# Separate fill schedules for each engine, with the LSTM step and the expert second product split into schedulable parts

A Trainium2 kernel in raw Bass, reviewed for correctness before it was run.

## The reference

~~~python
import numpy as np
import jax
import jax.numpy as jnp
def _softmax(x, axis=-1):
    return jax.nn.softmax(x, axis=axis)
def _gelu(x):
    return jax.nn.gelu(x, approximate=True)
def _silu(x):
    return jax.nn.silu(x)
def _sigmoid(x):
    return jax.nn.sigmoid(x)
def _layernorm(x, axis=-1, eps=1e-05):
    m = jnp.mean(x, axis=axis, keepdims=True)
    v = jnp.var(x, axis=axis, keepdims=True)
    return (x - m) / jnp.sqrt(v + eps)
def _scatter_add(tgt, idx, src, axis=0):
    return tgt.at[idx].add(src)
def _segment_sum(src, seg, n):
    return jax.ops.segment_sum(src, seg, n)
kernel_name = 'mk_adj_ffn_d1_adj_r2_0e735d'
def setup_inputs(seed: int=0):
    np.random.seed(seed)
    _w = jnp.asarray
    def _rec_inputs():
        import jax
        import jax.numpy as jnp
        _gk = jax.random.key(seed)
        x = -0.000125 + 0.9999 * jax.random.normal(jax.random.fold_in(_gk, 1), (32, 256, 128), jnp.float32)
        _a = jax.random.bernoulli(jax.random.fold_in(_gk, 2), 0.0078125, (256, 256))
        _a = jnp.logical_or(_a, jnp.swapaxes(_a, -1, -2))
        _a = jnp.logical_or(_a, jnp.eye(256, dtype=bool))
        _af = _a.astype(jnp.float32)
        _af = _af * jax.random.uniform(jax.random.fold_in(_gk, 3), (256, 256), jnp.float32, 0.05, 0.000488281)
        adj = _af
        return (x, adj)
    x, adj = _rec_inputs()
    def _L0_gnn_setup():
        import jax, jax.numpy as jnp
        import numpy as np
        B, T, D, H = (64, 1024, 128, 128)
        MAX_SKIP = 4
        def _lstm_last(Wih, Whh, bih, bhh, xs):
            N, _, Hd = xs.shape
            bias = bih + bhh
            def step(carry, x_t):
                h, c = carry
                g = x_t @ Wih.T + h @ Whh.T + bias
                i, f, gg, o = jnp.split(g, 4, axis=-1)
                c = jax.nn.sigmoid(f) * c + jax.nn.sigmoid(i) * jnp.tanh(gg)
                h = jax.nn.sigmoid(o) * jnp.tanh(c)
                return ((h, c), None)
            init = (jnp.zeros((N, Hd), xs.dtype), jnp.zeros((N, Hd), xs.dtype))
            (h_last, _), _ = jax.lax.scan(step, init, jnp.swapaxes(xs, 0, 1))
            return h_last
        key = jax.random.key(seed)
        ks = jax.random.split(key, 8)
        s = 0.05
        x = jax.random.normal(ks[0], (B, T, D), jnp.float32)
        adj = jax.random.uniform(ks[1], (T, T), jnp.float32) / T
        Wg0 = jax.random.normal(ks[2], (D, H), jnp.float32) * s
        bg0 = jnp.zeros((H,), jnp.float32)
        Wg1 = jax.random.normal(ks[3], (H, H), jnp.float32) * s
        bg1 = jnp.zeros((H,), jnp.float32)
        Wih = jax.random.normal(ks[4], (MAX_SKIP, 4 * H, H), jnp.float32) * s
        Whh = jax.random.normal(ks[5], (MAX_SKIP, 4 * H, H), jnp.float32) * s
        bih = jax.random.normal(ks[6], (MAX_SKIP, 4 * H), jnp.float32) * s
        bhh = jax.random.normal(ks[7], (MAX_SKIP, 4 * H), jnp.float32) * s
        return dict(x=x, adj=adj, Wg0=Wg0, bg0=bg0, Wg1=Wg1, bg1=bg1, Wih=Wih, Whh=Whh, bih=bih, bhh=bhh)
    _L0_gnn_all = _L0_gnn_setup()
    _L0_gnn_in = {k: v for k, v in _L0_gnn_all.items() if k in ('Wg0', 'bg0', 'Wg1', 'bg1', 'Wih', 'Whh', 'bih', 'bhh')}
    del _L0_gnn_all
    def _L0_ffn_setup():
        import jax, jax.numpy as jnp
        import numpy as np
        B, K, D = (256, 16, 128)
        E = 32
        H = int(D * 0.25)
        key = jax.random.key(seed)
        ks = jax.random.split(key, 7)
        d_rs = D ** (-0.5)
        h_rs = H ** (-0.5)
        x = jax.random.normal(ks[0], (B, K, D), dtype=jnp.float32)
        router_w = jax.random.uniform(ks[1], (E, D), jnp.float32, -d_rs, d_rs)
        router_b = jax.random.uniform(ks[2], (E,), jnp.float32, -d_rs, d_rs)
        W1 = jax.random.uniform(ks[3], (E, D, H), jnp.float32, -h_rs, h_rs)
        b1 = jax.random.uniform(ks[4], (E, H), jnp.float32, -h_rs, h_rs)
        W2 = jax.random.uniform(ks[5], (E, H, D), jnp.float32, -d_rs, d_rs)
        b2 = jax.random.uniform(ks[6], (E, D), jnp.float32, -d_rs, d_rs)
        return {'x': x, 'router_w': router_w, 'router_b': router_b, 'W1': W1, 'b1': b1, 'W2': W2, 'b2': b2}
    _L0_ffn_all = _L0_ffn_setup()
    _L0_ffn_in = {k: v for k, v in _L0_ffn_all.items() if k in ('router_w', 'router_b', 'W1', 'b1', 'W2', 'b2')}
    del _L0_ffn_all
    return {'x': x, 'adj': adj, 'L0_gnn_Wg0': _L0_gnn_in['Wg0'], 'L0_gnn_bg0': _L0_gnn_in['bg0'], 'L0_gnn_Wg1': _L0_gnn_in['Wg1'], 'L0_gnn_bg1': _L0_gnn_in['bg1'], 'L0_gnn_Wih': _L0_gnn_in['Wih'], 'L0_gnn_Whh': _L0_gnn_in['Whh'], 'L0_gnn_bih': _L0_gnn_in['bih'], 'L0_gnn_bhh': _L0_gnn_in['bhh'], 'L0_ffn_router_w': _L0_ffn_in['router_w'], 'L0_ffn_router_b': _L0_ffn_in['router_b'], 'L0_ffn_W1': _L0_ffn_in['W1'], 'L0_ffn_b1': _L0_ffn_in['b1'], 'L0_ffn_W2': _L0_ffn_in['W2'], 'L0_ffn_b2': _L0_ffn_in['b2']}
def reference(x, adj, L0_gnn_Wg0, L0_gnn_bg0, L0_gnn_Wg1, L0_gnn_bg1, L0_gnn_Wih, L0_gnn_Whh, L0_gnn_bih, L0_gnn_bhh, L0_ffn_router_w, L0_ffn_router_b, L0_ffn_W1, L0_ffn_b1, L0_ffn_W2, L0_ffn_b2):
    import jax
    import jax.numpy as jnp
    def _L0_gnn_ref(x, adj, Wg0, bg0, Wg1, bg1, Wih, Whh, bih, bhh):
        import jax, jax.numpy as jnp
        import numpy as np
        B, T, D, H = (64, 1024, 128, 128)
        MAX_SKIP = 4
        def _lstm_last(Wih, Whh, bih, bhh, xs):
            N, _, Hd = xs.shape
            bias = bih + bhh
            def step(carry, x_t):
                h, c = carry
                g = x_t @ Wih.T + h @ Whh.T + bias
                i, f, gg, o = jnp.split(g, 4, axis=-1)
                c = jax.nn.sigmoid(f) * c + jax.nn.sigmoid(i) * jnp.tanh(gg)
                h = jax.nn.sigmoid(o) * jnp.tanh(c)
                return ((h, c), None)
            init = (jnp.zeros((N, Hd), xs.dtype), jnp.zeros((N, Hd), xs.dtype))
            (h_last, _), _ = jax.lax.scan(step, init, jnp.swapaxes(xs, 0, 1))
            return h_last
        h = jax.nn.relu(jnp.einsum('ts,bsh->bth', adj, x @ Wg0 + bg0))
        h = jax.nn.relu(jnp.einsum('ts,bsh->bth', adj, h @ Wg1 + bg1))
        Bv, Tv, Hd = h.shape
        for p in range(1, MAX_SKIP + 1):
            nw = Tv // p
            wins = h[:, :nw * p, :].reshape(Bv * nw, p, Hd)
            last = _lstm_last(Wih[p - 1], Whh[p - 1], bih[p - 1], bhh[p - 1], wins)
            idx = jnp.arange(nw) * p + (p - 1)
            h = h.at[:, idx, :].set(last.reshape(Bv, nw, Hd))
        return h
    def _L0_ffn_ref(x, router_w, router_b, W1, b1, W2, b2):
        import jax, jax.numpy as jnp
        import numpy as np
        B, K, D = (256, 16, 128)
        E = 32
        H = int(D * 0.25)
        xf = x.reshape(-1, D)
        logits = xf @ router_w.T + router_b
        idx = jnp.argmax(logits, axis=-1)
        w1t = jnp.take(W1, idx, axis=0)
        h = jnp.einsum('nd,ndh->nh', xf, w1t) + jnp.take(b1, idx, axis=0)
        h = jax.nn.relu(h)
        w2t = jnp.take(W2, idx, axis=0)
        out = jnp.einsum('nh,nhd->nd', h, w2t) + jnp.take(b2, idx, axis=0)
        out = jax.nn.relu(out)
        return out.reshape(x.shape)
    x = x + _L0_gnn_ref(_layernorm(x, axis=-1), adj, L0_gnn_Wg0, L0_gnn_bg0, L0_gnn_Wg1, L0_gnn_bg1, L0_gnn_Wih, L0_gnn_Whh, L0_gnn_bih, L0_gnn_bhh)
    x = x + _L0_ffn_ref(_layernorm(x, axis=-1), L0_ffn_router_w, L0_ffn_router_b, L0_ffn_W1, L0_ffn_b1, L0_ffn_W2, L0_ffn_b2)
    return x
_drawn_inputs = setup_inputs
def setup_inputs(seed=0):
    import zlib
    import numpy as np
    out = dict(_drawn_inputs(seed))
    spreads = {'L0_gnn_bg0': (0.0, 0.8), 'L0_gnn_bg1': (0.0, 0.8)}
    factors = {'adj': 8.0,
     'L0_gnn_Wg0': 8.0,
     'L0_gnn_Wg1': 8.0,
     'L0_gnn_Wih': 5.205,
     'L0_gnn_Whh': 5.102,
     'L0_ffn_b1': 4.087}
    for name, (base, spread) in spreads.items():
        noise = np.random.default_rng([zlib.crc32(name.encode()), seed]).standard_normal(out[name].shape)
        drawn = base * np.exp(spread * noise) if base else spread * noise
        out[name] = jnp.asarray(drawn.astype(out[name].dtype))
    for name, factor in factors.items():
        out[name] = (out[name] * factor).astype(out[name].dtype)
    return out
~~~

## The kernel before

This version passed the check below.

Parts that the change does not touch are left out, as marked.

~~~python
from contextlib import ExitStack
import concourse.bass as bass
from concourse import mybir
F32 = mybir.dt.float32
F32R = mybir.dt.float32r
BF16 = mybir.dt.bfloat16
ALU = mybir.AluOpType
ACT = mybir.ActivationFunctionType
AX = mybir.AxisListType
P = 128
GB = 4
HALF = 512
EPS = 1e-5
UNPICKED = -1e30
I_, F_, G_, O_ = 0, 1, 2, 3
def lstm_steps(max_p):
    steps = [(1, 0, 0), (1, 0, 1)]
    for p in range(2, max_p + 1):
        steps += [(p, s, None) for s in range(p)]
    return steps
def gates_of(s):
    return (I_, G_, O_) if s == 0 else (I_, G_, F_, O_)
STEPS = lstm_steps(4)
NSTEP = len(STEPS)
TILE = {}
for _n, (_p, _s, _c) in enumerate(STEPS):
    for _q in gates_of(_s):
        TILE[_n, _q] = len(TILE)
NTILE = len(TILE)
def tile_before(n, gate):
    for m in range(n - 1, -1, -1):
        if (m, gate) in TILE:
            return 0, TILE[m, gate]
    return 1, max(t for (m, q), t in TILE.items() if q == gate)
STAGE_GROUP = {"G": 1, "A": -1, "B": -1, "T": -2}
FILL = [
    "T:m1 A:t G:s T:m2",
    "T:m3 A:n T:m4 G:c T:m5",
    "T:m6 A:x G:f T:m7",
    "A:l T:f G:y0 A:o T:e B:t G:y1 A:m0",
    "A:m1 B:n G:w0",
    "A:m2 B:x A:m3",
    "A:m4 G:w1 B:l A:m5",
    "G:z0 A:m6 B:o",
    "A:m7 G:z1",
    "A:f G:a0 A:e",
    "G:a1 B:m0",
]
FILL = [[(u[0], u.replace(":", "")[1:]) for u in slot.split()] for slot in FILL]
_ORDER = [u[0] for slot in FILL for u in slot if u[0] in "TB"]
assert _ORDER == sorted(_ORDER, reverse=True)
NEQ = 8
GNN_UNITS = ["y0", "y1", "w0", "w1", "z0", "z1", "a0", "a1"]
EXP_UNITS = ["t", "x", "l", "o"] + [f"m{k}" for k in range(NEQ)] + ["e"]
UNIT = {"G": {u: n for n, u in enumerate(GNN_UNITS)}}
UNIT["A"] = UNIT["B"] = UNIT["T"] = {u: n for n, u in enumerate(EXP_UNITS)}
NGNN, NEXP = len(GNN_UNITS), len(EXP_UNITS)
def bank_of(stage, unit):
    return 1 + int(unit[1]) % 2 if unit[0] == "m" else 0
FLAT = [(st, u) for slot in FILL for st, u in slot if u in UNIT[st]]
def bank_before(stage, unit, present):
    at = FLAT.index((stage, unit))
    for back in range(3):
        for st, u in reversed(FLAT[:at] if back == 0 else FLAT):
            if bank_of(st, u) == bank_of(stage, unit) and present(st, back):
                return st, u, back
    return None
SETUP = ["adj", "bm0", "wg0", "wg1", "bias"] + [f"ih{p}" for p in range(4)] + \
        [f"hh{p}" for p in range(1, 4)] + ["router", "w1", "w2", "b2"]
SETUP_AT = {name: n + 1 for n, name in enumerate(SETUP)}
SETUP_PE = ["adj", "bm0", "bias"] + [f"ih{p}" for p in range(4)] + [f"hh{p}" for p in range(1, 4)]
SETUP_PE_AT = {name: n + 1 for n, name in enumerate(SETUP_PE)}
SETUP_ACT = ["adj", "wg0", "wg1"] + [f"ih{p}" for p in range(4)] + [f"hh{p}" for p in range(1, 4)] + \
            ["router", "w1", "w2"]
SETUP_ACT_AT = {name: n + 1 for n, name in enumerate(SETUP_ACT)}
def gnn_lstm_moe(nc, x, adj, Wg0, bg0, Wg1, bg1, Wih, Whh, bih, bhh, router_w, router_b, W1, b1, W2, b2, out):
    B, T, D = x.shape
    NG = B // GB
    TOK = GB * T
    KT = T // P
    TILES = TOK // P
    E, _, HE = W1.shape
    EQ = E * HE // P
    EPT = P // HE
    MP = Wih.shape[0]
    assert D == P and KT == 2 and TILES == 8 and EQ == 8 and MP == 4 and TOK == 2 * HALF and E == 32
    ctx = ExitStack()
    with ctx:
        def sb(name, shape, dt=F32):
            return ctx.enter_context(nc.sbuf_tensor(name, shape, dt))
        def sem(name):
            return ctx.enter_context(nc.semaphore(name))
# ... lines 93 to 99 left out
        w1_hi, w1_lo = (sb(f"w1_{v}", [P, E * HE], F32R) for v in ("hi", "lo"))
        w2_hi, w2_lo = (sb(f"w2_{v}", [P, EQ, P], F32R) for v in ("hi", "lo"))
        rT_hi, rT_lo = (sb(f"rT_{v}", [P, E], F32R) for v in ("hi", "lo"))
        wg_raw = sb("wg_raw", [P, 2, P])
# ... lines 104 to 124 left out
        HT = TILES // 2
# ... lines 126 to 166 left out
        gate_ps = [ctx.enter_context(nc.psum_tensor(f"gate_ps{q}", [P, HALF], F32)) for q in range(4)]
        fill_ps = [ctx.enter_context(nc.psum_tensor(f"fill_ps{q}", [P, HALF], F32)) for q in range(3)]
        acc_ps = ctx.enter_context(nc.psum_tensor("acc_ps", [P, HALF], F32))
# ... lines 170 to 195 left out
        out_v = out.rearrange("(n b) (k s) d -> n s (b k) d", b=GB, s=P)
        def columns(n):
            p, s, chunk = STEPS[n]
            return HALF if p == 1 else (T // p) * GB
        def tokens(hi_or_lo, n, last=False):
            p, s, chunk = STEPS[n]
            if p == 1:
                v = hi_or_lo if last is False else hi_or_lo[:, :, :].rearrange("p t b -> p (t b)")
                return v[:, chunk * HALF:(chunk + 1) * HALF]
            a = p - 1 if last else s
            return hi_or_lo[:, a:a + p * (T // p - 1) + 1:p, :]
        def as_tokens(flat, n):
            return flat if STEPS[n][0] == 1 else flat.rearrange("p (t b) -> p t b", b=GB)
        def is_last(n):
            p, s, _ = STEPS[n]
            return s == p - 1
        def wait(eng, s, g, per_group, value):
            if isinstance(g, int):
                if per_group * g + value > 0:
                    eng.wait_ge(s, per_group * g + value)
            else:
                eng.wait_ge(s, g * per_group + value)
        def per_group(stage):
            return NGNN if stage == "G" else NEXP
        def is_ready(eng, stage, g, unit):
            wait(eng, ready[stage], g, per_group(stage), UNIT[stage][unit] + 1)
        def is_drained(eng, stage, g, unit):
            wait(eng, drained[stage], g, per_group(stage), UNIT[stage][unit] + 1)
        def x2_is_taken(eng, g):
            if not (isinstance(g, int) and g < 0):
                is_drained(eng, "A", g, "t")
                is_drained(eng, "B", g, "t")
        def exists(stage, i):
            return not isinstance(i, int) or 0 <= i + STAGE_GROUP[stage] < NG
        def bank_is_free(eng, i, stage, unit):
            at = bank_before(stage, unit, lambda st, back: exists(st, i - back))
            if at is not None:
                st, u, back = at
                is_drained(eng, st, i - back + STAGE_GROUP[st], u)
        def fill(slot, i, do):
            for stage, unit in FILL[slot]:
                if exists(stage, i):
                    do(i, stage, i + STAGE_GROUP[stage], unit)
        def half_of(stage):
            return 0 if stage == "A" else 1
        block = ctx.enter_context(nc.Block())
        def run(eng, body):
            for i in range(-1, 3):
                body(i)
            with eng.Fori(3, NG - 1) as i:
                body(i)
            for i in range(NG - 1, NG + 2):
                body(i)
        def has_lstm(i):
            return not isinstance(i, int) or 0 <= i < NG
        @block.sync
        def _(sp):
# ... lines 253 to 268 left out
            for dst, src in loads:
                sp.dma_start(dst, src).then_inc(w_loaded, 16)
            assert len(loads) == N_LOADS
            def body(i):
                if exists("G", i) and not (isinstance(i, int) and i == -1):
                    wait(sp, ln1_read, i + 1, 1, 0)
                    sp.dma_start(x_nat[:, :, :], x_v[i + 1]).then_inc(xnat_loaded, 16)
# ... lines 276 to 280 left out
        def _(pool):
# ... lines 282 to 285 left out
            nc.gpsimd.iota(rank[:, :], pattern=[[-1, E]], base=E, channel_multiplier=0,
                           allow_small_or_imprecise_dtypes=True).then_inc(const_made, 1)
            pool.wait_ge(const_made, 5)
            for m in (ident, ident16):
                nc.gpsimd.affine_select(out=m[:, :], in_=m[:, :], compare_op=ALU.not_equal, fill=1.0, base=0,
                                        pattern=[[-1, P]], channel_multiplier=1).then_inc(const_made, 1)
            def power(g, ve, rs, a, b, var, rstd):
                wait(pool, var, g, 1, 1)
                nc.gpsimd.tensor_tensor(rs[:, a:b], ve[:, a:b], half_neg[:, a:b], ALU.pow).then_inc(rstd, 1)
            def unit(i, stage, g, u):
                if (stage, u) == ("G", "s"):
                    power(g, ve1, rs1, 0, TILES, ln1_var, ln1_rstd)
                elif (stage, u) == ("G", "f"):
                    wait(pool, ln1_hi, g, 1, 1)
                    nc.gpsimd.tensor_tensor(xn_lo[:, :, :], xn[:, :, :], xn_hi[:, :, :].bitcast(F32), ALU.subtract)\
                        .then_inc(xn_ready, 1)
                elif stage in "AB" and u == "t":
                    a = half_of(stage) * HT
                    power(g, ve2, rs2, a, a + HT, ln2_var[stage], ln2_rstd[stage])
                elif stage in "ABT" and u == "e":
                    is_drained(pool, stage, g, "e")
                    a = half_of(stage) * HT
                    pool.dma_start(out_v[g][:, a:a + HT, :], obuf[:, a:a + HT, :]).then_inc(stored[stage], 16)
            def whole_h(g):
                wait(pool, h_lo_ready, g, NSTEP, NSTEP)
                if not (isinstance(g, int) and g == 0):
                    is_ready(pool, "A", g - 1, "t")
                    is_ready(pool, "B", g - 1, "t")
# ... lines 314 to 316 left out
            def selector():
                pool.wait_ge(b1_split, 1)
                pool.wait_ge(xn_ready, 1)
                for r in range(3):
                    if r > 0:
                        pool.wait_ge(b1_sel_made, r)
                    src = b1_part[E * r:E * r + E, r, :].unsqueeze(1).to_broadcast([E, E, HE])
                    nc.gpsimd.affine_select(
                        out=b1_sel[E * r:E * r + E, :, :, :].rearrange("p q e h -> p (q e) h"), in_=src,
                        compare_op=ALU.is_equal, fill=UNPICKED if r == 0 else 0.0, base=0,
                        pattern=[[-1, E], [0, HE]], channel_multiplier=1).then_inc(b1_sel_made, 1)
                pool.wait_ge(b1_sel_made, 3)
            def body(i):
                for n in range(NSTEP):
                    fill(n, i, unit)
                if has_lstm(i):
                    whole_h(i)
                if isinstance(i, int) and i == -1:
                    selector()
            run(pool, body)
            for stage in "AB":
                pool.wait_ge(stored[stage], 16 * NG)
        @block.tensor
        def _(pe):
            def three(o, w_hi, w_lo, r_hi, r_lo, start, stop):
                nc.tensor.matmul(o, w_hi, r_hi, start=start, stop=False)
                nc.tensor.matmul(o, w_lo, r_hi, start=False, stop=False)
                return nc.tensor.matmul(o, w_hi, r_lo, start=False, stop=stop)
            pe.wait_ge(const_made, 7)
            pe.wait_ge(adj_loaded, 16)
            for k in range(KT):
                for t in range(KT):
                    mm = nc.tensor.transpose(fill_ps[0][:, k * T + t * P:k * T + t * P + P],
                                             adj_raw[:, t, k * P:k * P + P], ident[:, :])
            mm.then_inc(setup_pe, 1)
            pe.wait_ge(setup_done, SETUP_AT["adj"])
            for k in range(KT):
                nc.tensor.matmul(fill_ps[1][:, 0:T], ones_r[:, :], adjT_hi[:, k, :], start=(k == 0), stop=False)
                mm = nc.tensor.matmul(fill_ps[1][:, 0:T], ones_r[:, :], adjT_lo[:, k, :], start=False, stop=(k == KT - 1))
            mm.then_inc(setup_pe, 1)
            pe.wait_ge(w_loaded, 16 * N_LOADS)
            pe.wait_ge(dve_tmp, 1)
            nc.tensor.transpose(fill_ps[2][:, 0:E], r_raw[:, :], ident[0:E, 0:E])
            nc.tensor.transpose(fill_ps[2][:, E:E + 4 * MP], bsum[:, :], ident[0:4 * MP, 0:4 * MP])\
                .then_inc(setup_pe, 1)
            for n, name in enumerate(SETUP_PE[3:]):
                raw, p = (wih_raw, int(name[2])) if name[0] == "i" else (whh_raw, int(name[2]))
                if n >= 4:
                    pe.wait_ge(setup_done, SETUP_AT[SETUP_PE[3 + n - 4]])
                for q in range(4):
                    mm = nc.tensor.transpose(gate_ps[n % 4][:, q * P:q * P + P], raw[:, 4 * p + q, :], ident[:, :])
                mm.then_inc(setup_pe, 1)
            def gnn(i, g, unit):
                kind, u = unit[0], int(unit[1])
                bank_is_free(pe, i, "G", unit)
                if kind == "y":
# ... lines 373 to 388 left out
                else:
                    is_drained(pe, "G", g, f"z{u}")
                    for bb in range(2):
                        o = fill_ps[0][:, bb * T:bb * T + T]
                        for k in range(KT):
                            c = slice((bb * KT + k) * P, (bb * KT + k) * P + P)
                            mm = three(o, yz_hi[:, u, c], yz_lo[:, u, c], adjT_hi[:, k, :], adjT_lo[:, k, :],
                                       k == 0, k == KT - 1)
                mm.then_inc(ready["G"], 1)
            def gates_x(g, n):
                p, s, _ = STEPS[n]
                N = columns(n)
                if p == 1:
                    is_drained(pe, "G", g, "a1")
                    r_hi, r_lo = tokens(hin_hi, n), tokens(hin_lo, n)
                else:
                    r_hi, r_lo = tokens(hb_hi, n), tokens(hb_lo, n)
                    if s == 0:
                        wait(pe, h_lo_ready, g, NSTEP, n)
                for q in gates_of(s):
                    back, t = tile_before(n, q)
                    wait(pe, gate_done, g, NTILE, t + 1 - back * NTILE)
                    c = slice(q * P, q * P + P)
                    mm = three(as_tokens(gate_ps[q][:, 0:N], n), wih_hi[:, p - 1, c], wih_lo[:, p - 1, c],
                               r_hi, r_lo, True, s == 0)
                    if s == 0:
                        mm.then_inc(gate_ready, 1)
            def gates_h(g, n):
                p, s, _ = STEPS[n]
                N = columns(n)
                wait(pe, h_hi_ready, g, NSTEP, n)
                for q in gates_of(s):
                    c = slice(q * P, q * P + P)
                    nc.tensor.matmul(gate_ps[q][:, 0:N], whh_hi[:, p - 2, c], hs_hi[:, 0:N], start=False, stop=False)
                    nc.tensor.matmul(gate_ps[q][:, 0:N], whh_lo[:, p - 2, c], hs_hi[:, 0:N], start=False, stop=False)
                wait(pe, h_lo_ready, g, NSTEP, n)
                for q in gates_of(s):
                    nc.tensor.matmul(gate_ps[q][:, 0:N], whh_hi[:, p - 2, q * P:q * P + P], hs_lo[:, 0:N],
                                     start=False, stop=True).then_inc(gate_ready, 1)
            def second_product(stage, g, q):
                if q == 0:
                    if stage == "A":
                        if not (isinstance(g, int) and g == 0):
                            wait(pe, orel_ready["B"], g, 1, 0)
                    else:
                        wait(pe, orel_ready["A"], g, 1, 1)
                is_drained(pe, stage, g, f"m{q}")
                return three(acc_ps[:, :], w2_hi[:, q, :], w2_lo[:, q, :], hm_hi[:, q % 2, :], hm_lo[:, q % 2, :],
                             q == 0, False).then_inc(w2_used[stage], 1)
            def expert(i, stage, g, unit):
                if unit == "n":
                    return
                h = half_of(stage)
                o = fill_ps[bank_of(stage, unit)]
                c = slice(h * HALF, h * HALF + HALF)
                if unit == "f":
                    second_product(stage, g, EQ - 1)
                    nc.tensor.matmul(acc_ps[:, :], b2_sel[:, :], ohT[:, c], start=False, stop=True)\
                        .then_inc(acc_ready[stage], 1)
                    return
                bank_is_free(pe, i, stage, unit)
                if unit == "t":
                    wait(pe, hfull_ready, g, 1, 1)
                    cols = hfull[:, :, :].rearrange("p b t -> p (b t)")
                    for j in range(HT):
                        at = (HT * h + j) * P
                        mm = nc.tensor.transpose(o[:, j * P:j * P + P], cols[:, at:at + P], ident[:, :])
                elif unit == "x":
                    wait(pe, xn2_ready[stage], g, 1, 1)
                    for j in range(HT):
                        mm = nc.tensor.transpose(o[:, j * P:j * P + P], xn2[:, HT * h + j, :], ident[:, :])
                elif unit == "l":
                    is_drained(pe, stage, g, "x")
                    for j in range(HT):
                        t = slice(h * HALF + j * P, h * HALF + j * P + P)
                        mm = three(o[:, j * E:j * E + E], xT_hi[:, t], xT_lo[:, t], rT_hi[:, :], rT_lo[:, :], True, True)
                elif unit == "o":
                    wait(pe, oh_step[stage], g, 7, 7)
                    o16 = o[:, :].bitcast(BF16)
                    for j in range(HT):
                        mm = nc.tensor.transpose(o16[0:3 * E, j * P:j * P + P], oh3[:, HT * h + j, :], ident16[:, :])
                elif unit[0] == "m":
                    q = int(unit[1])
                    if q == 0:
                        is_drained(pe, stage, g, "o")
                    nc.tensor.matmul(o[:, :], b1_sel[:, q, :, :].rearrange("p e h -> p (e h)"), ohT[:, c],
                                     start=True, stop=False)
                    mm = three(o[:, :], w1_hi[:, q * P:q * P + P], w1_lo[:, q * P:q * P + P], xT_hi[:, c], xT_lo[:, c],
                               False, True)
                else:
                    wait(pe, orel_ready[stage], g, 1, 1)
                    for j in range(HT):
                        mm = nc.tensor.transpose(o[:, j * P:j * P + P], orel[:, j * P:j * P + P], ident[:, :])
                mm.then_inc(ready[stage], 1)
                if unit[0] == "m" and unit != "m0":
                    second_product(stage, g, int(unit[1]) - 1)
            def unit(i, stage, g, u):
                if stage != "G":
                    expert(i, stage, g, u)
                elif u in UNIT["G"]:
                    gnn(i, g, u)
            pe.wait_ge(setup_done, SETUP_AT["wg1"])
            def body(i):
                for n in range(NSTEP):
                    if has_lstm(i):
                        if STEPS[n][1] == 0:
                            gates_x(i, n)
                        else:
                            gates_h(i, n)
                        if n + 1 < NSTEP and STEPS[n + 1][1] > 0:
                            gates_x(i, n + 1)
                    fill(n, i, unit)
                if isinstance(i, int) and i == -1:
                    pe.wait_ge(setup_done, SETUP_AT["b2"])
                    pe.wait_ge(b1_sel_made, 3)
            run(pe, body)
        @block.scalar
        def _(act):
            def hi_of(dst, src):
                return nc.scalar.copy(dst, src)
            act.wait_ge(setup_pe, SETUP_PE_AT["adj"])
# ... lines 510 to 513 left out
            for n, name in enumerate(SETUP_PE[3:]):
                act.wait_ge(setup_pe, SETUP_PE_AT[name])
                dst = wih_hi[:, n, :] if n < 4 else whh_hi[:, n - 4, :]
                hi_of(dst, gate_ps[n % 4][:, :]).then_inc(setup_hi, 1)
            act.wait_ge(setup_pe, SETUP_PE_AT["bias"])
            hi_of(rT_hi[:, :], fill_ps[2][:, 0:E]).then_inc(setup_hi, 1)
            hi_of(w1_hi[:, :], w1_raw).then_inc(setup_hi, 1)
            hi_of(w2_hi[:, :, :], w2_raw[:, :, :]).then_inc(setup_hi, 1)
            def gnn(g, unit):
                if unit == "s":
                    return
                if unit == "c":
                    if not (isinstance(g, int) and g == 0):
                        is_drained(act, "G", g - 1, "y1")
                    wait(act, ln1_shift, g, 1, 1)
                    for j in range(TILES):
                        a = nc.scalar.activation(xn[:, j, :], x_nat[:, j, :], ACT.Identity, bias=mrs1[:, j:j + 1],
                                                 scale=rs1[:, j:j + 1])
                    a.then_inc(ln1_read, 1)
                    return
                if unit == "f":
                    wait(act, ln1_read, g, 1, 1)
                    hi_of(xn_hi[:, :, :], xn[:, :, :]).then_inc(ln1_hi, 1)
                    return
                kind, u, n = unit[0], int(unit[1]), UNIT["G"][unit]
                if kind in "wz":
                    wait(act, gnn_biased, g, 4, n - 1)
# ... lines 541 to 543 left out
                        a = hi_of(yz_hi[:, u, :], gf[:, u, :])
                else:
                    is_ready(act, "G", g, unit)
                    if kind == "y":
                        a = hi_of(yz_hi[:, u, :], fill_ps[0][:, :])
                    else:
                        o = hin_hi[:, :].rearrange("p (t b) -> p b t", b=GB)[:, 2 * u:2 * u + 2, :]
                        a = nc.scalar.activation(o, fill_ps[0][:, :].rearrange("p (b t) -> p b t", b=2), ACT.Relu)
                a.then_inc(gnn_hi, 1)
            def lstm(g, n):
                p, s, _ = STEPS[n]
                N = columns(n)
                if n == 0:
                    wait(act, h_hi_ready, g, NSTEP, 0)
                for q in gates_of(s):
                    wait(act, gate_ready, g, NTILE, TILE[n, q] + 1)
                    nc.scalar.activation(gact[:, n % 2, q, 0:N], gate_ps[q][:, 0:N], ACT.Tanh if q == G_ else ACT.Sigmoid,
                                         bias=gbias[:, 4 * (p - 1) + q:4 * (p - 1) + q + 1]).then_inc(gate_done, 1)
                wait(act, cell_ready, g, NSTEP, n + 1)
                nc.scalar.activation(tc[:, 0:N], cell[:, 0:N], ACT.Tanh).then_inc(tanh_ready, 1)
            def expert(stage, g, unit):
                h = half_of(stage)
                c = slice(h * HALF, h * HALF + HALF)
                o = fill_ps[bank_of(stage, unit)]
                if unit == "x":
                    is_ready(act, stage, g, unit)
                    hi_of(xT_hi[:, c], o[:, :]).then_inc(xT_hi_ready[stage], 1)
                elif unit == "o":
                    is_ready(act, stage, g, unit)
                    nc.scalar.copy(ohT[:, c], o[:, :].bitcast(BF16)[0:3 * E, 0:HALF]).then_inc(drained[stage], 1)
                elif unit[0] == "m":
                    q = int(unit[1])
                    if q > 1:
                        wait(act, w2_used[stage], g, EQ, q - 1)
                    is_ready(act, stage, g, unit)
                    nc.scalar.activation(hm_hi[:, q % 2, :], o[:, :], ACT.Relu).then_inc(hm_hi_ready[stage], 1)
                elif unit == "f":
                    wait(act, acc_ready[stage], g, 1, 1)
                    nc.scalar.activation(orel[:, :], acc_ps[:, :], ACT.Relu).then_inc(orel_ready[stage], 1)
            def unit(i, stage, g, u):
                if stage == "G":
                    gnn(g, u)
                else:
                    expert(stage, g, u)
            def body(i):
                for n in range(NSTEP):
                    if has_lstm(i):
                        lstm(i, n)
                    fill(n, i, unit)
                if isinstance(i, int) and i == -1:
                    act.wait_ge(setup_done, SETUP_AT["bias"])
            run(act, body)
        @block.vector
        def _(dve):
            links = [0]
            def link(ins):
                links[0] += 1
                ins.then_inc(dve_tmp, 1)
                dve.wait_ge(dve_tmp, links[0])
            def lo_of(dst, src, hi, op0=ALU.max, scalar=None):
                if scalar is None:
                    return nc.vector.tensor_tensor(dst, src, hi.bitcast(F32), ALU.subtract)
                return nc.vector.scalar_tensor_tensor(out=dst, in0=src, scalar=scalar, in1=hi.bitcast(F32), op0=op0,
                                                      op1=ALU.subtract)
            def statistics(g, src, st, mv, ve, a, b, stat, aggr, var):
                for j in range(a, b):
                    last = nc.vector.bn_stats(st[:, j, :], src[:, j, :])
                last.then_inc(stat, 1)
                wait(dve, stat, g, 1, 1)
                nc.vector.memset(pause[:, :], 0.0)
                for j in range(a, b):
                    last = nc.vector.bn_aggr(mv[:, j, :], st[:, j, :])
                last.then_inc(aggr, 1)
                wait(dve, aggr, g, 1, 1)
                nc.vector.tensor_scalar(ve[:, a:b], mv[:, a:b, 1], EPS, None, ALU.add).then_inc(var, 1)
            def gnn(g, unit):
                if unit == "f":
                    return
                if unit == "c":
                    wait(dve, ln1_rstd, g, 1, 1)
                    nc.vector.scalar_tensor_tensor(out=mrs1[:, :], in0=mv1[:, :, 0], scalar=-1.0, in1=rs1[:, :],
                                                   op0=ALU.mult, op1=ALU.mult).then_inc(ln1_shift, 1)
                    return
                if unit == "s":
# ... lines 628 to 630 left out
                    return
                kind, u, n = unit[0], int(unit[1]), UNIT["G"][unit]
                o = fill_ps[0]
                if kind in "wz":
# ... lines 635 to 646 left out
                        a = lo_of(yz_lo[:, u, :], gf[:, u, :], yz_hi[:, u, :])
                else:
                    wait(dve, gnn_hi, g, NGNN, n + 1)
                    if kind == "y":
                        a = lo_of(yz_lo[:, u, :], o[:, :], yz_hi[:, u, :])
                    else:
                        tb = lambda v: v[:, :].rearrange("p (t b) -> p b t", b=GB)[:, 2 * u:2 * u + 2, :]
                        a = lo_of(tb(hin_lo), o[:, :].rearrange("p (b t) -> p b t", b=2), tb(hin_hi), scalar=0.0)
                a.then_inc(drained["G"], 1)
            def lstm(g, n):
                p, s, _ = STEPS[n]
                N = columns(n)
                gate = lambda q: gact[:, n % 2, q, 0:N]
                done = lambda q: wait(dve, gate_done, g, NTILE, TILE[n, q] + 1)
                done(G_)
                if s == 0:
                    nc.vector.tensor_tensor(cell[:, 0:N], gate(I_), gate(G_), ALU.mult).then_inc(cell_ready, 1)
                else:
                    nc.vector.tensor_tensor(ig[:, 0:N], gate(I_), gate(G_), ALU.mult).then_inc(prod_ready, 1)
                    done(F_)
                    nc.vector.tensor_tensor(fc[:, 0:N], gate(F_), cell[:, 0:N], ALU.mult).then_inc(prod_ready, 1)
                    later = [m for m in range(NSTEP) if STEPS[m][1] > 0]
                    wait(dve, prod_ready, g, 2 * len(later), 2 * later.index(n) + 2)
                    nc.vector.tensor_tensor(cell[:, 0:N], ig[:, 0:N], fc[:, 0:N], ALU.add).then_inc(cell_ready, 1)
                done(O_)
                wait(dve, tanh_ready, g, NSTEP, n + 1)
                if n == 0:
                    wait(dve, hfull_ready, g, 1, 0)
                nc.vector.tensor_tensor(hf[:, 0:N], gate(O_), tc[:, 0:N], ALU.mult).then_inc(hf_ready, 1)
                wait(dve, hf_ready, g, NSTEP, n + 1)
                if is_last(n):
                    hi, lo = tokens(hb_hi, n, last=True), tokens(hb_lo, n, last=True)
                    src = as_tokens(hf[:, 0:N], n)
                else:
                    hi, lo, src = hs_hi[:, 0:N], hs_lo[:, 0:N], hf[:, 0:N]
                nc.vector.tensor_copy(hi, src).then_inc(h_hi_ready, 1)
                wait(dve, h_hi_ready, g, NSTEP, n + 1)
                lo_of(lo, src, hi).then_inc(h_lo_ready, 1)
            def expert(stage, g, unit):
                h = half_of(stage)
                a, b = h * HT, h * HT + HT
                c = slice(h * HALF, h * HALF + HALF)
                o = fill_ps[bank_of(stage, unit)]
                by_tile = o[:, :].rearrange("p (a b) -> p a b", b=P)
                if unit == "t":
# ... lines 692 to 695 left out
                    statistics(g, x2, st2, mv2, ve2, a, b, ln2_stat[stage], ln2_aggr[stage], ln2_var[stage])
                elif unit == "n":
                    wait(dve, ln2_rstd[stage], g, 1, 1)
                    for j in range(a, b):
                        last = nc.vector.tensor_scalar(xn2[:, j, :], x2[:, j, :], mv2[:, j, 0:1], rs2[:, j:j + 1],
                                                       ALU.subtract, ALU.mult)
                    last.then_inc(xn2_ready[stage], 1)
                elif unit == "x":
                    wait(dve, xT_hi_ready[stage], g, 1, 1)
                    lo_of(xT_lo[:, c], o[:, :], xT_hi[:, c]).then_inc(drained[stage], 1)
                elif unit == "l":
                    is_ready(dve, stage, g, unit)
                    full = [P, HT, E]
                    L, C, M, X = lg[:, a:b, :], cand[:, a:b, :], lmax[:, a:b, :], best[:, a:b, :]
# ... lines 710 to 724 left out
                elif unit[0] == "m":
                    q = int(unit[1])
                    wait(dve, hm_hi_ready[stage], g, EQ, q + 1)
                    lo_of(hm_lo[:, q % 2, :], o[:, :], hm_hi[:, q % 2, :], scalar=0.0).then_inc(drained[stage], 1)
                elif unit == "e":
                    is_ready(dve, stage, g, unit)
                    wait(dve, stored[stage], g, 16, 0)
                    nc.vector.tensor_tensor(obuf[:, a:b, :], by_tile, x2[:, a:b, :], ALU.add).then_inc(drained[stage], 1)
            def unit(i, stage, g, u):
                if stage == "G":
                    gnn(g, u)
                else:
                    expert(stage, g, u)
# ... lines 738 to 742 left out
            dve.wait_ge(setup_pe, SETUP_PE_AT["bm0"])
            nc.vector.tensor_scalar(bm0[:, :], fill_ps[1][:, 0:T], bg0col[:, 0:1], None, ALU.mult).then_inc(setup_done, 1)
            for n in range(2):
                dve.wait_ge(setup_hi, SETUP_ACT_AT[f"wg{n}"])
# ... lines 747 to 754 left out
            lo_of(rT_lo[:, :], fill_ps[2][:, 0:E], rT_hi[:, :]).then_inc(setup_done, 1)
            dve.wait_ge(setup_hi, SETUP_ACT_AT["w1"])
            lo_of(w1_lo[:, :], w1_raw, w1_hi[:, :]).then_inc(setup_done, 1)
            dve.wait_ge(setup_hi, SETUP_ACT_AT["w2"])
            lo_of(w2_lo[:, :, :], w2_raw[:, :, :], w2_hi[:, :, :]).then_inc(setup_done, 1)
            for raw, rest, part in ((b1_raw, b1_rest, b1_part), (b2_raw, b2_rest, b2_part)):
                src = raw[:, :]
                for r in range(3):
                    link(nc.vector.tensor_copy(part[:, r, :], src))
                    if r < 2:
                        link(nc.vector.tensor_tensor(rest[:, r, :], src, part[:, r, :], ALU.subtract))
                        src = rest[:, r, :]
                if raw is b1_raw:
                    nc.vector.engine_nop().then_inc(b1_split, 1)
            for r in range(3):
                a = nc.vector.tensor_copy(b2_sel[E * r:E * r + E, :], b2_part[E * r:E * r + E, r, :])
            a.then_inc(setup_done, 1)
            def body(i):
                for n in range(NSTEP):
                    if has_lstm(i):
                        lstm(i, n)
                    fill(n, i, unit)
            run(dve, body)
N_LOADS = 18
_INS = ["x", "adj", "L0_gnn_Wg0", "L0_gnn_bg0", "L0_gnn_Wg1", "L0_gnn_bg1", "L0_gnn_Wih", "L0_gnn_Whh", "L0_gnn_bih",
        "L0_gnn_bhh", "L0_ffn_router_w", "L0_ffn_router_b", "L0_ffn_W1", "L0_ffn_b1", "L0_ffn_W2", "L0_ffn_b2"]
def kernel(**inputs):
    import numpy as _np
    import concourse.bacc as _bacc
    from concourse import mybir as _mybir
    from concourse.bass_utils import run_bass_kernel_spmd as _run
    nc = _bacc.Bacc("TRN2", target_bir_lowering=False, num_devices=1)
    arrays, args = {}, []
    for name in _INS:
        a = _np.ascontiguousarray(inputs[name])
        arrays[f"in_{name}_dram"] = a
        args.append(nc.dram_tensor(f"in_{name}_dram", a.shape, _mybir.dt.from_np(a.dtype), kind="ExternalInput").ap())
    shape = arrays["in_x_dram"].shape
    args.append(nc.dram_tensor("out_0_dram", shape, _mybir.dt.float32, kind="ExternalOutput").ap())
# ... lines 794 to 797 left out
~~~

## The change

The single shared `FILL` table becomes one table per engine (PE, ACT, DVE, with Pool following DVE). Each slot is divided by `|` into work placed before and after the middle of an LSTM step. The second expert product becomes its own unit `q0`..`q7` instead of riding behind the next `m` unit, and the ACT and DVE LSTM bodies are split into `gates`/`cell_tanh` and `new_cell`/`new_h`. The aim is to let each engine's interleaving be tuned independently, starting from an arrangement equivalent to the old one.

~~~diff
--- before.py
+++ after.py
@@ -32,37 +32,68 @@
         if (m, gate) in TILE:
             return 0, TILE[m, gate]
     return 1, max(t for (m, q), t in TILE.items() if q == gate)
 STAGE_GROUP = {"G": 1, "A": -1, "B": -1, "T": -2}
-FILL = [
-    "T:m1 A:t G:s T:m2",
-    "T:m3 A:n T:m4 G:c T:m5",
-    "T:m6 A:x G:f T:m7",
-    "A:l T:f G:y0 A:o T:e B:t G:y1 A:m0",
-    "A:m1 B:n G:w0",
-    "A:m2 B:x A:m3",
-    "A:m4 G:w1 B:l A:m5",
-    "G:z0 A:m6 B:o",
-    "A:m7 G:z1",
-    "A:f G:a0 A:e",
-    "G:a1 B:m0",
-]
-FILL = [[(u[0], u.replace(":", "")[1:]) for u in slot.split()] for slot in FILL]
-_ORDER = [u[0] for slot in FILL for u in slot if u[0] in "TB"]
-assert _ORDER == sorted(_ORDER, reverse=True)
 NEQ = 8
+FILL = {
+    "PE": [
+        "| T:m1 T:q0 A:t T:m2 T:q1",
+        "| T:m3 T:q2 T:m4 T:q3 T:m5 T:q4",
+        "| T:m6 T:q5 A:x T:m7 T:q6",
+        "| A:l T:q7 G:y0 A:o T:e B:t G:y1 A:m0",
+        "| A:m1 A:q0 G:w0",
+        "| A:m2 A:q1 B:x A:m3 A:q2",
+        "| A:m4 A:q3 G:w1 B:l A:m5 A:q4",
+        "| G:z0 A:m6 A:q5 B:o",
+        "| A:m7 A:q6 G:z1",
+        "| A:q7 G:a0 A:e",
+        "| G:a1 B:m0",
+    ],
+    "ACT": [
+        "| T:m1 T:m2",
+        "| T:m3 T:m4 G:c T:m5",
+        "| T:m6 A:x G:f T:m7",
+        "| T:q7 G:y0 A:o G:y1 A:m0",
+        "| A:m1 G:w0",
+        "| A:m2 B:x A:m3",
+        "| A:m4 G:w1 A:m5",
+        "| G:z0 A:m6 B:o",
+        "| A:m7 G:z1",
+        "| A:q7 G:a0",
+        "| G:a1 B:m0",
+    ],
+    "DVE": [
+        "| T:m1 A:t G:s T:m2",
+        "| T:m3 A:n T:m4 G:c T:m5",
+        "| T:m6 A:x T:m7 G:f",
+        "| A:l G:y0 T:e B:t G:y1 A:m0",
+        "| A:m1 B:n G:w0",
+        "| A:m2 B:x A:m3",
+        "| A:m4 G:w1 B:l A:m5",
+        "| G:z0 A:m6",
+        "| A:m7 G:z1",
+        "| G:a0 A:e",
+        "| G:a1 B:m0",
+    ],
+}
+FILL = {eng: [[[(u[0], u[2:]) for u in part.split()] for part in slot.split("|")] for slot in slots]
+        for eng, slots in FILL.items()}
+FLAT = {eng: [u for slot in slots for part in slot for u in part] for eng, slots in FILL.items()}
+for _order in FLAT.values():
+    _order = [st for st, u in _order if st in "TB"]
+    assert _order == sorted(_order, reverse=True)
 GNN_UNITS = ["y0", "y1", "w0", "w1", "z0", "z1", "a0", "a1"]
 EXP_UNITS = ["t", "x", "l", "o"] + [f"m{k}" for k in range(NEQ)] + ["e"]
 UNIT = {"G": {u: n for n, u in enumerate(GNN_UNITS)}}
 UNIT["A"] = UNIT["B"] = UNIT["T"] = {u: n for n, u in enumerate(EXP_UNITS)}
 NGNN, NEXP = len(GNN_UNITS), len(EXP_UNITS)
 def bank_of(stage, unit):
     return 1 + int(unit[1]) % 2 if unit[0] == "m" else 0
-FLAT = [(st, u) for slot in FILL for st, u in slot if u in UNIT[st]]
+BANK_USERS = [(st, u) for st, u in FLAT["PE"] if u in UNIT[st]]
 def bank_before(stage, unit, present):
-    at = FLAT.index((stage, unit))
+    at = BANK_USERS.index((stage, unit))
     for back in range(3):
-        for st, u in reversed(FLAT[:at] if back == 0 else FLAT):
+        for st, u in reversed(BANK_USERS[:at] if back == 0 else BANK_USERS):
             if bank_of(st, u) == bank_of(stage, unit) and present(st, back):
                 return st, u, back
     return None
 SETUP = ["adj", "bm0", "wg0", "wg1", "bias"] + [f"ih{p}" for p in range(4)] + \
@@ -231,10 +262,10 @@
             at = bank_before(stage, unit, lambda st, back: exists(st, i - back))
             if at is not None:
                 st, u, back = at
                 is_drained(eng, st, i - back + STAGE_GROUP[st], u)
-        def fill(slot, i, do):
-            for stage, unit in FILL[slot]:
+        def fill(eng, slot, part, i, do):
+            for stage, unit in FILL[eng][slot][part]:
                 if exists(stage, i):
                     do(i, stage, i + STAGE_GROUP[stage], unit)
         def half_of(stage):
             return 0 if stage == "A" else 1
@@ -327,9 +358,10 @@
                         pattern=[[-1, E], [0, HE]], channel_multiplier=1).then_inc(b1_sel_made, 1)
                 pool.wait_ge(b1_sel_made, 3)
             def body(i):
                 for n in range(NSTEP):
-                    fill(n, i, unit)
+                    for part in range(2):
+                        fill("DVE", n, part, i, unit)
                 if has_lstm(i):
                     whole_h(i)
                 if isinstance(i, int) and i == -1:
                     selector()
@@ -432,21 +464,21 @@
                             wait(pe, orel_ready["B"], g, 1, 0)
                     else:
                         wait(pe, orel_ready["A"], g, 1, 1)
                 is_drained(pe, stage, g, f"m{q}")
-                return three(acc_ps[:, :], w2_hi[:, q, :], w2_lo[:, q, :], hm_hi[:, q % 2, :], hm_lo[:, q % 2, :],
-                             q == 0, False).then_inc(w2_used[stage], 1)
+                three(acc_ps[:, :], w2_hi[:, q, :], w2_lo[:, q, :], hm_hi[:, q % 2, :], hm_lo[:, q % 2, :],
+                      q == 0, False).then_inc(w2_used[stage], 1)
+                if q == EQ - 1:
+                    c = slice(half_of(stage) * HALF, half_of(stage) * HALF + HALF)
+                    nc.tensor.matmul(acc_ps[:, :], b2_sel[:, :], ohT[:, c], start=False, stop=True)\
+                        .then_inc(acc_ready[stage], 1)
             def expert(i, stage, g, unit):
-                if unit == "n":
+                if unit[0] == "q":
+                    second_product(stage, g, int(unit[1]))
                     return
                 h = half_of(stage)
                 o = fill_ps[bank_of(stage, unit)]
                 c = slice(h * HALF, h * HALF + HALF)
-                if unit == "f":
-                    second_product(stage, g, EQ - 1)
-                    nc.tensor.matmul(acc_ps[:, :], b2_sel[:, :], ohT[:, c], start=False, stop=True)\
-                        .then_inc(acc_ready[stage], 1)
-                    return
                 bank_is_free(pe, i, stage, unit)
                 if unit == "t":
                     wait(pe, hfull_ready, g, 1, 1)
                     cols = hfull[:, :, :].rearrange("p b t -> p (b t)")
@@ -479,26 +511,25 @@
                     wait(pe, orel_ready[stage], g, 1, 1)
                     for j in range(HT):
                         mm = nc.tensor.transpose(o[:, j * P:j * P + P], orel[:, j * P:j * P + P], ident[:, :])
                 mm.then_inc(ready[stage], 1)
-                if unit[0] == "m" and unit != "m0":
-                    second_product(stage, g, int(unit[1]) - 1)
             def unit(i, stage, g, u):
-                if stage != "G":
+                if stage == "G":
+                    gnn(i, g, u)
+                else:
                     expert(i, stage, g, u)
-                elif u in UNIT["G"]:
-                    gnn(i, g, u)
             pe.wait_ge(setup_done, SETUP_AT["wg1"])
             def body(i):
                 for n in range(NSTEP):
                     if has_lstm(i):
                         if STEPS[n][1] == 0:
                             gates_x(i, n)
                         else:
                             gates_h(i, n)
-                        if n + 1 < NSTEP and STEPS[n + 1][1] > 0:
-                            gates_x(i, n + 1)
-                    fill(n, i, unit)
+                    fill("PE", n, 0, i, unit)
+                    if has_lstm(i) and n + 1 < NSTEP and STEPS[n + 1][1] > 0:
+                        gates_x(i, n + 1)
+                    fill("PE", n, 1, i, unit)
                 if isinstance(i, int) and i == -1:
                     pe.wait_ge(setup_done, SETUP_AT["b2"])
                     pe.wait_ge(b1_sel_made, 3)
             run(pe, body)
@@ -519,10 +550,8 @@
             hi_of(rT_hi[:, :], fill_ps[2][:, 0:E]).then_inc(setup_hi, 1)
             hi_of(w1_hi[:, :], w1_raw).then_inc(setup_hi, 1)
             hi_of(w2_hi[:, :, :], w2_raw[:, :, :]).then_inc(setup_hi, 1)
             def gnn(g, unit):
-                if unit == "s":
-                    return
                 if unit == "c":
                     if not (isinstance(g, int) and g == 0):
                         is_drained(act, "G", g - 1, "y1")
                     wait(act, ln1_shift, g, 1, 1)
@@ -549,17 +578,19 @@
                     else:
                         o = hin_hi[:, :].rearrange("p (t b) -> p b t", b=GB)[:, 2 * u:2 * u + 2, :]
                         a = nc.scalar.activation(o, fill_ps[0][:, :].rearrange("p (b t) -> p b t", b=2), ACT.Relu)
                 a.then_inc(gnn_hi, 1)
-            def lstm(g, n):
+            def gates(g, n):
                 p, s, _ = STEPS[n]
                 N = columns(n)
                 if n == 0:
                     wait(act, h_hi_ready, g, NSTEP, 0)
                 for q in gates_of(s):
                     wait(act, gate_ready, g, NTILE, TILE[n, q] + 1)
                     nc.scalar.activation(gact[:, n % 2, q, 0:N], gate_ps[q][:, 0:N], ACT.Tanh if q == G_ else ACT.Sigmoid,
                                          bias=gbias[:, 4 * (p - 1) + q:4 * (p - 1) + q + 1]).then_inc(gate_done, 1)
+            def cell_tanh(g, n):
+                N = columns(n)
                 wait(act, cell_ready, g, NSTEP, n + 1)
                 nc.scalar.activation(tc[:, 0:N], cell[:, 0:N], ACT.Tanh).then_inc(tanh_ready, 1)
             def expert(stage, g, unit):
                 h = half_of(stage)
@@ -576,9 +607,9 @@
                     if q > 1:
                         wait(act, w2_used[stage], g, EQ, q - 1)
                     is_ready(act, stage, g, unit)
                     nc.scalar.activation(hm_hi[:, q % 2, :], o[:, :], ACT.Relu).then_inc(hm_hi_ready[stage], 1)
-                elif unit == "f":
+                elif unit == "q7":
                     wait(act, acc_ready[stage], g, 1, 1)
                     nc.scalar.activation(orel[:, :], acc_ps[:, :], ACT.Relu).then_inc(orel_ready[stage], 1)
             def unit(i, stage, g, u):
                 if stage == "G":
@@ -587,10 +618,13 @@
                     expert(stage, g, u)
             def body(i):
                 for n in range(NSTEP):
                     if has_lstm(i):
-                        lstm(i, n)
-                    fill(n, i, unit)
+                        gates(i, n)
+                    fill("ACT", n, 0, i, unit)
+                    if has_lstm(i):
+                        cell_tanh(i, n)
+                    fill("ACT", n, 1, i, unit)
                 if isinstance(i, int) and i == -1:
                     act.wait_ge(setup_done, SETUP_AT["bias"])
             run(act, body)
         @block.vector
@@ -652,9 +686,9 @@
                     else:
                         tb = lambda v: v[:, :].rearrange("p (t b) -> p b t", b=GB)[:, 2 * u:2 * u + 2, :]
                         a = lo_of(tb(hin_lo), o[:, :].rearrange("p (b t) -> p b t", b=2), tb(hin_hi), scalar=0.0)
                 a.then_inc(drained["G"], 1)
-            def lstm(g, n):
+            def new_cell(g, n):
                 p, s, _ = STEPS[n]
                 N = columns(n)
                 gate = lambda q: gact[:, n % 2, q, 0:N]
                 done = lambda q: wait(dve, gate_done, g, NTILE, TILE[n, q] + 1)
@@ -667,13 +701,15 @@
                     nc.vector.tensor_tensor(fc[:, 0:N], gate(F_), cell[:, 0:N], ALU.mult).then_inc(prod_ready, 1)
                     later = [m for m in range(NSTEP) if STEPS[m][1] > 0]
                     wait(dve, prod_ready, g, 2 * len(later), 2 * later.index(n) + 2)
                     nc.vector.tensor_tensor(cell[:, 0:N], ig[:, 0:N], fc[:, 0:N], ALU.add).then_inc(cell_ready, 1)
-                done(O_)
+            def new_h(g, n):
+                N = columns(n)
+                wait(dve, gate_done, g, NTILE, TILE[n, O_] + 1)
                 wait(dve, tanh_ready, g, NSTEP, n + 1)
                 if n == 0:
                     wait(dve, hfull_ready, g, 1, 0)
-                nc.vector.tensor_tensor(hf[:, 0:N], gate(O_), tc[:, 0:N], ALU.mult).then_inc(hf_ready, 1)
+                nc.vector.tensor_tensor(hf[:, 0:N], gact[:, n % 2, O_, 0:N], tc[:, 0:N], ALU.mult).then_inc(hf_ready, 1)
                 wait(dve, hf_ready, g, NSTEP, n + 1)
                 if is_last(n):
                     hi, lo = tokens(hb_hi, n, last=True), tokens(hb_lo, n, last=True)
                     src = as_tokens(hf[:, 0:N], n)
@@ -771,10 +807,13 @@
             a.then_inc(setup_done, 1)
             def body(i):
                 for n in range(NSTEP):
                     if has_lstm(i):
-                        lstm(i, n)
-                    fill(n, i, unit)
+                        new_cell(i, n)
+                    fill("DVE", n, 0, i, unit)
+                    if has_lstm(i):
+                        new_h(i, n)
+                    fill("DVE", n, 1, i, unit)
             run(dve, body)
 N_LOADS = 18
 _INS = ["x", "adj", "L0_gnn_Wg0", "L0_gnn_bg0", "L0_gnn_Wg1", "L0_gnn_bg1", "L0_gnn_Wih", "L0_gnn_Whh", "L0_gnn_bih",
         "L0_gnn_bhh", "L0_ffn_router_w", "L0_ffn_router_b", "L0_ffn_W1", "L0_ffn_b1", "L0_ffn_W2", "L0_ffn_b2"]
~~~

## The check

The check is the build for the chip, then a run in the instruction-level simulator with its race detector on. The run must end, and the outputs must be finite and agree with the reference within bounds. The ways it can end:

A. it passes
B. a data race: two accesses to the same memory (SBUF, PSUM or DRAM) that nothing orders, a PSUM bank conflict among them
C. a semaphore race: a wait that different increments can meet, or an increment or clear that is not ordered with a wait and can change what the wait sees
D. deadlock or hang: instructions wait on each other for ever, whether the build finds the cycle, the simulator stops, or the run times out
E. NaN or inf turns up in an output or on the way
F. wrong values: finite, but they differ from the reference by more than the check allows
G. a read of memory that was never written or still holds another tile's data, or an access out of bounds
H. the build refuses the kernel: no space, an operand or instruction that the hardware rules do not allow, or a check of the builder such as low-precision accumulation
I. the chip stops the program with an error

## The review, before the run

The main risk is that three hand-written orders no longer agree on a semaphore count or bank order. The check is therefore to expand each engine's old and new stream.

**Parsing.** Every slot starts with `|`, so `slot.split("|")` gives an empty part 0 and one full part 1. `u[2:]` yields the same names as the old `replace`. All three tables have 11 slots, and `NSTEP` = 2+2+3+4 = 11. In each flattened list every T precedes every B, so the assert holds.

**LSTM split.** Part 0 is empty everywhere.
- PE still runs gates(n), then `gates_x(i, n + 1)`, then the fill.
- ACT still runs `gates`, `cell_tanh`, fill, and DVE runs `new_cell`, `new_h`, fill.
- `new_h` needs only `N`, computed locally. Its wait on `TILE[n, O_] + 1` equals the old `done(O_)`, and `gact[:, n % 2, O_, 0:N]` is the old `gate(O_)`.
- `cell_tanh` also recomputes its own `N`.

**PE stream.** The old code emitted `second_product(k-1)` straight after each `m{k}` for k ≥ 1, and `f` emitted product 7 plus the `b2_sel` matmul.
- Slot 0 was m1, q0, A:t, m2, q1. The new slot is `T:m1 T:q0 A:t T:m2 T:q1`.
- Slot 2 was m6, q5, A:x, m7, q6, and it matches.
- Slot 3 has `T:q7` where `T:f` stood, and slot 9 has `A:q7` where `A:f` stood.
- Slots 4 to 8 put each `A:q` directly behind its `A:m`.
- The omitted `n`, `s`, `c` and `f` entries did nothing on PE, apart from the expert `f`, which is now `q7`.

**acc_ps.** Each group still gets eight `three(...)` calls with `q == 0` as start, then the b2 matmul with `stop=True`. `w2_used` rises 8 times and `acc_ready` once per half. The column slice uses `half_of(stage)`, which is 1 for T as before. Both waits on `orel_ready` are unchanged. `q` returns before `bank_is_free`, as the old `f` unit did.

**fill_ps banks.** `BANK_USERS` filters `FLAT["PE"]` by `UNIT`, which drops the `q` units. It gives T:m1, A:t, T:m2 … G:a1, B:m0, identical to the old `FLAT`, so every `bank_before` result is the same.

**ACT stream.** It had real work only for G:c/f/y/w/z/a and expert x/o/m/f.
- The new list keeps these in the old order. For example, slot 3 is f→`T:q7`, y0, A:o, y1, A:m0.
- `elif unit == "q7"` replaces `"f"` and meets both `T:q7` and `A:q7`.
- The removed `s` early return is not needed, since ACT lists no `G:s`.

**DVE stream.** It drops `f` and `o`. ACT makes the `drained` increment for `o`, and no visible DVE branch handles it. `G:f` moves behind `T:m7`, but DVE's `gnn` returns at once for `f`. All of m0..m7, t, n, x, l, e and the GNN units appear once per stage as before.

**Pool.** It follows the DVE table and acts only on G:s, G:f, expert t and e. The order A:t, G:s, G:f, T:e, B:t, A:e is the old one. Moving `G:f` behind `T:m7` does not matter, because Pool does nothing for `m7`.

**Prologue, Fori, epilogue.** `exists`, `has_lstm` and `run` are untouched. The extra `has_lstm(i)` test before `gates_x` covers the same trips. Counts per group are unchanged, so symbolic waits keep their values.

**Numerics, shapes, memory.** No instruction, operand or allocation changes.

**Least trust.** The hand-copied tables deserve it most, above all DVE slots 3, 7 and 9, where units were deleted. The deletions rest on DVE having no `o` or expert `f` branch in the omitted lines. An omitted use of the old list-shaped `FLAT` or `FILL` would also break the build, but nothing visible suggests one.

Chances: A 96%, B 0.7%, C 0.6%, D 1%, E 0.2%, F 0.5%, G 0.2%, H 0.7%, I 0.1%.

Forecast: A

## The result

The version passed the check.

## Why

The change holds because each engine's issued stream is the old one, although the tables that generate it are new.

**Position inside a step.** Every slot begins with `|`, so part 0 is empty and part 1 holds the whole list. `gates` then `cell_tanh`, and `new_cell` then `new_h`, therefore run back to back. PE still issues `gates_x(i, n + 1)` before any fill. `new_h` keeps the wait on gate O as `TILE[n, O_] + 1`.

**PE order.** Formerly `second_product` ran behind each `m` unit except `m0`, and `f` ran product 7 and the `b2_sel` matmul. The new list spells this out: `T:m1 T:q0 A:t T:m2 T:q1` in slot 0, through `T:q7` and `A:q7` where `T:f` and `A:f` stood. Each half still makes eight `w2_used` increments and one `acc_ready` increment. Losing one of `A:q1` to `A:q7` from the PE table would leave `w2_used` short, and `acc_ready` too if it is `A:q7`, so ACT would in time wait for ever (not run).

**hm_hi across halves.** ACT waits on `w2_used` only `if q > 1`. For `m0` and `m1` of a new half, reuse of the two buffers is covered twice: by PE order through `is_ready`, and by ACT's own `acc_ready` wait at `q7`, which stands ahead of the next half's `m0` and `m1` in the ACT table. In the PE table:
- `A:q6` is in slot 8, ahead of `B:m0` in slot 10. `A:q7` is in slot 9, ahead of the next trip's `T:m1`.
- `T:q7` is in slot 3, ahead of `A:m0` in the same slot and `A:m1` in slot 4.
- Had a `q7`, together with the units that must stay behind it, slid behind the next half's `m1` in both the PE and the ACT tables, ACT could have written `hm_hi[:, 1, :]` while product 7 still read it. This is not run.

**fill_ps banks.** `BANK_USERS` filters `FLAT["PE"]` by `UNIT`. The `q` units are in no `UNIT`, so the list equals the old `FLAT` and `bank_before` gives the same predecessors. Building it from the DVE table, which has no `o` entries, would have made `BANK_USERS.index` fail on `o` (not run).

**ACT.** `elif unit == "q7"` takes over the work of `"f"`, and ACT's table has both `T:q7` and `A:q7`. Had the branch kept the old name, `orel` would never be written and the `e` unit on PE would wait on `orel_ready` for ever (not run).

**DVE and Pool.** The DVE table drops expert `f` and `o`. ACT does the `drained` increment for `o`. Pool uses the DVE table and acts on `G:s`, `G:f`, `t` and `e`, whose relative order is unchanged. `G:f` stays in the DVE table although DVE's `gnn` returns at once for it, because Pool needs it to make `xn_lo`. Removing it as dead on DVE would have left `xn_ready` without increments, and `selector` waits on that semaphore.

**What the evidence settles.** The earlier version passed and so did this one, which agrees with equal streams. Lines left out, such as the rest of DVE's `l` branch, were not compared. The pass says nothing of speed: with part 0 empty, no work has yet moved into the middle of a step.

## On a chip

A simulator pass leaves open the real overlap of the engines. The PSUM skill page says two engines accessing the same bank and quadrant at the same time raise a collision error, so the `drained` and `ready` waits must also hold under hardware timing. Nothing shown ran on a chip.

## The review in hindsight

The forecast was right. The deciding step was expanding the tables against the old implicit rules: "`BANK_USERS` filters `FLAT["PE"]` by `UNIT`, which drops the `q` units", together with the slot-by-slot match of `second_product` behind each `m`. Finding part 0 empty settled the split LSTM functions.

One point went unnamed. The review closed `acc_ps` and `fill_ps` but never named the two `hm_hi` and `hm_lo` buffers. For `m0` and `m1` ACT has no `w2_used` wait, so their reuse across halves is covered by where `q6` and `q7` stand in the PE list and by where `q7`, with its `acc_ready` wait, stands in the ACT list. The positions are unchanged, so the conclusion stood through the equality of the streams. A change that moved a `q` unit would have needed this separate check.

It rightly stated that dropping `o` from DVE rested partly on lines left out.

## What to carry to other kernels

When one shared schedule becomes a table per engine, expand each table to its real instruction stream and compare it with the old stream, including work that used to ride implicitly behind another unit. Check who else reads a table: here Pool follows the DVE list, so an entry that does nothing on DVE is still required. Before moving a unit later, look for buffers whose reuse has no wait of its own, such as waits skipped for the first entries of a ring, and find which other waits and program orders, on each engine, cover them.
